# A change to a kernel

A Trainium2 kernel in raw Bass. Each change is traced through the code before it is run; then its result is given, and at the end why.

## The inputs

From the reference program:

~~~python
kernel_name = 'mk_seq_postln_d1_jaxref_r8_803af0'
_drawn_inputs = setup_inputs
def setup_inputs(seed: int=0):
    np.random.seed(seed)
    _w = jnp.asarray
    def _L0_attn_setup():
        import jax, jax.numpy as jnp
        import numpy as np
        NUM_HEADS = 16
        HIDDEN = 128
        HEAD_DIM = HIDDEN // NUM_HEADS
        def _rope_cos_sin(S, head_dim):
            inv = 1.0 / 10000.0 ** (jnp.arange(0, head_dim, 2, dtype=jnp.float32) / head_dim)
            t = jnp.arange(S, dtype=jnp.float32)
            ang = jnp.outer(t, inv)
            return (jnp.cos(ang), jnp.sin(ang))
        def _apply_rope(x, cos, sin):
            B, S, nh, hd = x.shape
            xr = x[..., 0::2]
            xi = x[..., 1::2]
            c = cos[None, :, None, :]
            s = sin[None, :, None, :]
            or_ = xr * c - xi * s
            oi_ = xr * s + xi * c
            return jnp.stack([or_, oi_], axis=-1).reshape(B, S, nh, hd)
        key = jax.random.key(seed)
        k1, k2, k3, k4, k5 = jax.random.split(key, 5)
        std = 1.0 / np.sqrt(HIDDEN)
        return {'x': jax.random.normal(k1, (2, 256, HIDDEN), dtype=jnp.float32), 'wq': jax.random.normal(k2, (HIDDEN, HIDDEN), dtype=jnp.float32) * std, 'wk': jax.random.normal(k3, (HIDDEN, HIDDEN), dtype=jnp.float32) * std, 'wv': jax.random.normal(k4, (HIDDEN, HIDDEN), dtype=jnp.float32) * std, 'wo': jax.random.normal(k5, (HIDDEN, HIDDEN), dtype=jnp.float32) * std}
    _L0_attn_in = _L0_attn_setup()
    def _L0_ffn_setup():
        import jax, jax.numpy as jnp
        import numpy as np
        key = jax.random.key(seed)
        kx, kw = jax.random.split(key)
        x = jax.random.normal(kx, (32, 512, 128), dtype=jnp.float32)
        weight = jax.random.normal(kw, (128, 128), dtype=jnp.float32) * 0.01
        return {'x': x, 'weight': weight}
    _L0_ffn_in = _L0_ffn_setup()
    _d = {'L0_attn_x': _L0_attn_in['x'], 'L0_attn_wq': _L0_attn_in['wq'], 'L0_attn_wk': _L0_attn_in['wk'], 'L0_attn_wv': _L0_attn_in['wv'], 'L0_attn_wo': _L0_attn_in['wo'], 'L0_ffn_weight': _L0_ffn_in['weight']}
    _x0 = _d['L0_attn_x']
    _d['L0_attn_x'] = jax.random.normal(jax.random.fold_in(jax.random.key(seed), 1), (16, 512, 128), dtype=_x0.dtype)
    del _x0
    return _d
def setup_inputs(seed=0):
    import zlib
    import numpy as np
    out = dict(_drawn_inputs(seed))
    spreads = {}
    factors = {}
    for name, (base, spread) in spreads.items():
        noise = np.random.default_rng([zlib.crc32(name.encode()), seed]).standard_normal(out[name].shape)
        drawn = base * np.exp(spread * noise) if base else spread * noise
        out[name] = jnp.asarray(drawn.astype(out[name].dtype))
    for name, factor in factors.items():
        out[name] = (out[name] * factor).astype(out[name].dtype)
    return out
~~~

## The kernel

This version passes the check below. Parts that the changes do not touch are left out, as marked.

~~~python
from contextlib import ExitStack
import concourse.bass as bass
import numpy as np
from concourse import mybir
from concourse.alu_op_type import AluOpType as ALU
BATCH, SEQ, D = 16, 512, 128
HEADS = 16
HD = D // HEADS
P = 128
HALF = P // 2
TILES = SEQ // P
GROUPS = 4
GH = HEADS // GROUPS
PAIRS = GH // 2
STAGES = BATCH * GROUPS
STEPS = TILES * PAIRS
EPS = 1e-5
SCALE = HD ** -0.5
TERMS_Q = [0, 1, 2, 0, 1, 0]
TERMS_K = [0, 0, 0, 1, 1, 2]
TERM_ROWS = len(TERMS_Q) * HD
MAX_ROW = TERM_ROWS
QK_ROWS = MAX_ROW + 3
MAXIMA = PAIRS * TILES
BATCH_DENS = HEADS * SEQ // P
LEAD = 16
BLOCK = 4
FIRST, LAST = -28, STAGES * STEPS + 9 * STEPS
SLOTS = 6
V_SLOTS = 4
RING = 4
T_BANKS = 3
def stage_of(at):
    return at // STEPS, at % STEPS
def score_step(at):
    s = at + LEAD
    return s if 0 <= s < STAGES * STEPS else None
def shifted_step(at):
    return at if 0 <= at < STAGES * STEPS else None
def batch_at(at, slot, step, first=0):
    b, rest = divmod(at - slot * STEPS - step, GROUPS * STEPS)
    return b if rest == 0 and first <= b < BATCH else None
def prepared_at(at, slot, step, early):
    if at == early:
        return 1
    return batch_at(at, slot, step, 2)
def stage_at(at, slot, step):
    m, rest = divmod(at - slot * STEPS - step, STEPS)
    return m if rest == 0 and 0 <= m < STAGES else None
def query_at(at):
    return prepared_at(at, -8, 4, -16)
def key_at(at):
    return prepared_at(at, -7, 0, -12)
def value_at(at):
    return prepared_at(at, -7, 4, -8)
def maxima_at(at):
    return stage_at(at, -1, 4)
def mixed_at(at):
    b = batch_at(at, 6, 4)
    return b if b != BATCH - 1 else None
def first_dens_at(at):
    return at == (STAGES - 1) * STEPS
def out_at(at, half):
    b = batch_at(at, 7 + half, 4 - 4 * half)
    return b if b != BATCH - 1 else None
def uses_before(kinds):
    before, count = [], {}
    for kind in kinds:
        before.append(count.get(kind, 0))
        count[kind] = count.get(kind, 0) + 1
    return before
def ring_uses():
    kinds = []
    for at in range(FIRST, LAST, BLOCK):
        if query_at(at) is not None or key_at(at) is not None:
            kinds.append("qk")
        if value_at(at) is not None:
            kinds.append("value")
        if mixed_at(at) is not None:
            kinds.append("mixed")
        if first_dens_at(at):
            kinds.append("dens")
        if out_at(at, 0) is not None or out_at(at, 1) is not None:
            kinds.append("out")
        for step in range(at, at + BLOCK):
            if score_step(step) is not None:
                kinds += ["score", "score"]
    return kinds
def shifted_uses():
    kinds = []
    for at in range(FIRST, LAST, BLOCK):
        if maxima_at(at) is not None:
            kinds.append("maxima")
        for step in range(at, at + BLOCK):
            if shifted_step(step) is not None:
                kinds += ["shifted", "shifted"]
    return kinds
def rope_table():
    import numpy as np
    inv = (np.float32(1.0) / np.power(np.float32(10000.0), np.arange(0, HD, 2, dtype=np.float32) / np.float32(HD))).astype(np.float32)
    ang = (np.arange(SEQ, dtype=np.float32)[None, :] * inv[:, None]).astype(np.float32)
    cos, sin = np.cos(ang).astype(np.float32), np.sin(ang).astype(np.float32)
    tab = np.zeros((2, HD // 2, HEADS, 2, SEQ), np.float32)
    tab[:, :, :, 0, :] = cos[None, :, None, :]
    tab[0, :, :, 1, :] = -sin[:, None, :]
    tab[1, :, :, 1, :] = sin[:, None, :]
    return tab.reshape(P, 2, SEQ)
def body(nc, x_t, wq_t, wk_t, wv_t, wo_rows, wo_last, den_rows, wf, rope_tab, ident_in, y_out):
    fp32, bf16 = mybir.dt.float32, mybir.dt.bfloat16
    ACT = mybir.ActivationFunctionType
    AX = mybir.AxisListType
    qk_scr = nc.dram_tensor("qk_scr", (2, 2, 8, HD, 2, GROUPS, PAIRS, SEQ), bf16, kind="Internal").ap()
    o_scr = nc.dram_tensor("o_scr", (2, 2, GH, 2, 16, SEQ), fp32, kind="Internal").ap()
    rcp_scr = nc.dram_tensor("rcp_scr", (HEADS, SEQ), fp32, kind="Internal").ap()
    with ExitStack() as ctx:
        def sb(name, shape, dt=fp32):
            return ctx.enter_context(nc.sbuf_tensor(name, shape, dt))
        def ps(name, shape):
            return ctx.enter_context(nc.psum_tensor(name, shape, fp32))
        def sem(name):
            return ctx.enter_context(nc.semaphore(name))
# ... lines 122 to 126 left out
        wf_pos = sb("wf_pos", [P, D])
        wf_neg = sb("wf_neg", [P, D])
        wf_sign = sb("wf_sign", [P, D])
        wf_plus = sb("wf_plus", [P, D])
        wf_cen = sb("wf_cen", [P, D])
        w_x = sb("w_x", [P, 2, D])
        cos_sin = sb("cos_sin", [P, 2, SEQ])
        ident = sb("ident", [P, P])
        ident_b = sb("ident_b", [P, P], bf16)
        zeros = sb("zeros", [P, SEQ], bf16)
        ones = sb("ones", [P, SEQ], bf16)
        minus_half = sb("minus_half", [P, TILES])
        x_all = sb("x_all", [P, BATCH, SEQ])
        qk_raw = sb("qk_raw", [P, 2, 2, SEQ])
        qk_swap = sb("qk_swap", [P, 2, 2, SEQ])
        rope_a = sb("rope_a", [P, SEQ])
        rope_b = sb("rope_b", [P, SEQ])
        rope_r = sb("rope_r", [P, SEQ])
        rope_rest = sb("rope_rest", [P, SEQ])
        first_a = sb("first_a", [P, SEQ])
# ... lines 147 to 150 left out
        v_nat = sb("v_nat", [P, 3, TILES, D])
        qk_slot = sb("qk_slot", [P, SLOTS, 2, PAIRS, SEQ], bf16)
        v_slot = sb("v_slot", [P, V_SLOTS, TILES, GH, 32])
        neg_max = sb("neg_max", [P, 3, 2, PAIRS, TILES])
        max_rest = sb("max_rest", [P, 2, MAXIMA])
        max_parts = sb("max_parts", [P, 2, 3, MAXIMA], bf16)
        max_t = sb("max_t", [6 * MAXIMA, 2, P], bf16)
        probs = sb("probs", [P, TILES, PAIRS, 2, SEQ])
        o_sum = sb("o_sum", [P, 2, SEQ])
        den = sb("den", [P, BATCH_DENS])
        den_rcp = sb("den_rcp", [P, BATCH_DENS])
        att = sb("att", [P, 2, SEQ])
        att_n = sb("att_n", [P, SEQ])
        mixed = sb("mixed", [P, SEQ])
# ... lines 165 to 191 left out
        rows_set = sem("rows_set")
# ... lines 193 to 196 left out
        o_out_done = [sem(f"o_out_done{n}") for n in range(2)]
        den_in_done = sem("den_in_done")
        rcp_out_done = sem("rcp_out_done")
        att_in_done = sem("att_in_done")
# ... lines 201 to 204 left out
        t_full = sem("t_full")
        s_full = sem("s_full")
        pv_done = sem("pv_done")
        maxima_full = sem("maxima_full")
# ... lines 209 to 217 left out
        z_read = sem("z_read")
        o_read = sem("o_read")
        w_read = sem("w_read")
        first_rope = sem("first_rope")
        s_read = sem("s_read")
        rcp_ready = sem("rcp_ready")
        sums_ready = sem("sums_ready")
        setup_g = sem("setup_g")
        signs_g = sem("signs_g")
        msplit = sem("msplit")
        rope = sem("rope")
        v_staged = sem("v_staged")
        att_ready = sem("att_ready")
# ... lines 231 to 237 left out
        last_tile_ready = sem("last_tile_ready")
        last_z_full = sem("last_z_full")
        last_z_read = sem("last_z_read")
        last_sq_ready = sem("last_sq_ready")
        last_sums_ready = sem("last_sums_ready")
        last_var_ready = sem("last_var_ready")
        last_rstd_ready = sem("last_rstd_ready")
        last_y_ready = sem("last_y_ready")
        FIRST_STEPS, ROPE_STEPS, MSPLIT_STEPS, NORM_STEPS = 7, 7, 4, 5
        SETUP_CONST, SETUP_ALL = 2, 9
        SIGN_STEPS = 5
        SPREAD = 3 * 16
        RING_KINDS, T_KINDS = ring_uses(), shifted_uses()
        RING_BEFORE, T_BEFORE = uses_before(RING_KINDS), uses_before(T_KINDS)
        def ring_banks(kind):
            return iter([n % RING for n, k in enumerate(RING_KINDS) if k == kind])
        def t_banks(kind):
            return iter([n % T_BANKS for n, k in enumerate(T_KINDS) if k == kind])
        def rope_count(b, side, steps):
            return ((b - 1) * 2 + side) * ROPE_STEPS + steps
        dens_bank = [n % RING for n, kind in enumerate(RING_KINDS) if kind == "dens"][0]
        last_dens_banks = [t_ps[:, t, 0:P] for t in range(T_BANKS)] + [o_ps[:, 0:P]]
        block = ctx.enter_context(nc.Block())
        @block.sync
        def _(sp):
            def spread(b, side):
                terms = (TERMS_Q, TERMS_K)[side]
                for at, k in ((0, 3), (3, 2), (5, 1)):
                    first = terms[at]
                    if terms[at:at + k] == list(range(first, first + k)):
                        src = parts[:, side, first:first + k, :]
                    else:
                        src = parts[:, side, first:first + 1, :].to_broadcast([P, k, SEQ])
                    sp.dma_start(qk_scr[b & 1, side, at:at + k].rearrange("t r h g u c -> (r h g u) t c"), src) \
                        .then_inc(spread_done[side], 16)
            def gather(m):
                b, g = divmod(m, GROUPS)
                if m == 0:
                    sp.wait_ge(rows_set, 4 * 16)
                if m >= SLOTS:
                    sp.wait_ge(t_full, (m - SLOTS + 1) * 2 * STEPS)
                for side in range(2):
                    sp.wait_ge(spread_done[side], (b + 1) * SPREAD)
                    for h in range(2):
                        sp.dma_start(qk_slot[HALF * h:HALF * h + HALF, m % SLOTS, side, :, :],
                                     qk_scr[b & 1, side, :, :, h, g, :, :].rearrange("t r u c -> (t r) u c")) \
                            .then_inc(gather_done[m % SLOTS], 16)
            sp.dma_start(x_all[:, 0, :], x_t[0]).then_inc(x_in[0], 16)
            sp.dma_start(wq[:, :], wq_t).then_inc(w_in[0], 16)
            sp.dma_start(cos_sin[:, 0, :], rope_tab[:, 0, :]).then_inc(table_in[0], 16)
            sp.dma_start(wk[:, :], wk_t).then_inc(w_in[1], 16)
            sp.dma_start(cos_sin[:, 1, :], rope_tab[:, 1, :]).then_inc(table_in[1], 16)
            sp.dma_start(wv[:, :], wv_t).then_inc(w_in[2], 16)
            sp.wait_ge(setup_g, SETUP_CONST)
            for par in range(2):
                for side, const in ((0, zeros), (1, ones)):
                    sp.dma_start(qk_scr[par, side, 6:8].rearrange("t r h g u c -> (r h g u) t c"),
                                 const[:, :].unsqueeze(1).to_broadcast([P, 2, SEQ])).then_inc(rows_set, 16)
            sp.dma_start(x_all[:, 1, :], x_t[1]).then_inc(x_in[1], 16)
            sp.dma_start(ident[:, :], ident_in).then_inc(ident_done, 16)
            for dst, src in ((wf_in, wf), (wo, wo_rows)):
                sp.dma_start(dst[:, :], src).then_inc(wf_wo_in, 16)
            for side in range(2):
                sp.wait_ge(first_rope, (side + 1) * 2 * FIRST_STEPS)
                spread(0, side)
            for at in range(FIRST, LAST):
                if (b := prepared_at(at, -7, 2, -11)) is not None:
                    sp.wait_ge(qk_read, b * 2)
                    if b > 2:
                        sp.wait_ge(rope, rope_count(b - 2, 1, 2))
                    for half in range(2):
                        sp.dma_start(qk_swap[HALF * half:HALF * half + HALF, b % 2, :, :],
                                     qk_raw[HALF - HALF * half:P - HALF * half, b % 2, :, :]) \
                            .then_inc(swap_done[b % 2], 16)
                if (m := stage_at(at, -1, 5)) is not None:
                    sp.wait_ge(maxima_read, m + 1)
                    for h in range(2):
                        sp.dma_start(
                            qk_slot[HALF * h + MAX_ROW:HALF * h + QK_ROWS, m % SLOTS, 0, :, :]
                            .rearrange("p u (t c) -> p (u t) c", t=TILES),
                            max_t[3 * MAXIMA * h:3 * MAXIMA * h + 3 * MAXIMA, m % 2, :],
                        ).then_inc(mrow_done[m % 2], 16)
                if (m := stage_at(at, 1, 5)) is not None and m % 2 == 1 and m < STAGES - GROUPS:
                    j, b = m // 2, m // GROUPS
                    sp.wait_ge(o_read, j + 1)
                    if j % 2 == 0 and b >= 2:
                        sp.wait_ge(den_in_done, (b - 1) * 16)
                        sp.wait_ge(att_in_done, (b - 1) * 32)
                    sp.dma_start(o_scr[b & 1, j % 2].rearrange("j a r c -> (j a r) c"), o_sum[:, j % 2, :]) \
                        .then_inc(o_out_done[j % 2], 16)
                if (b := batch_at(at, 5, 0)) is not None and b < BATCH - 1:
                    for n in range(2):
                        sp.wait_ge(o_out_done[n], (b + 1) * 16)
                    if b:
                        sp.wait_ge(rcp_ready, b)
                        sp.wait_ge(att_ready, b)
                    sp.dma_start(den[:, :], o_scr[b & 1, :, :, :, HD, :].rearrange("q j a (e f) -> (q j a) e f", f=BATCH_DENS)) \
                        .then_inc(den_in_done, 16)
                    sp.dma_start(att[:, 0, :], o_scr[b & 1, :, :, :, 0:HD, :].rearrange("q j a d c -> d (q j a) c")) \
                        .then_inc(att_in_done, 16)
                if (b := batch_at(at, 5, 2)) is not None and b < BATCH - 1:
                    sp.wait_ge(rcp_ready, b + 1)
                    if b:
                        sp.wait_ge(att_in_done, b * 32)
                    sp.dma_start(rcp_scr.rearrange("q (e f) -> (q e) f", f=BATCH_DENS), den_rcp[:, :]) \
                        .then_inc(rcp_out_done, 16)
                if (b := batch_at(at, 5, 4)) is not None and b < BATCH - 1:
                    sp.wait_ge(rcp_out_done, (b + 1) * 16)
                    sp.dma_start(att[:, 1, :], rcp_scr.unsqueeze(0).to_broadcast([HD, HEADS, SEQ])) \
                        .then_inc(att_in_done, 16)
                if (b := prepared_at(at, -5, 6, 6)) is not None:
                    sp.wait_ge(rope, rope_count(b, 1, ROPE_STEPS))
                    if b >= 2:
                        sp.wait_ge(s_full, (b - 1) * GROUPS * 2 * STEPS)
                    for side in range(2):
                        spread(b, side)
                if (m := stage_at(at, -4, 7)) is not None:
                    gather(m)
                if (b := batch_at(at, 9, 1)) is not None and b < BATCH - 1:
                    sp.wait_ge(norm, (b + 1) * NORM_STEPS)
                    sp.dma_start(y_out[b].rearrange("(t p) d -> p t d", p=P), y[:, b % 2, :, :]) \
                        .then_inc(y_out_done[b % 2], 16)
                if (b := batch_at(at, -10, 7, 2)) is not None and b > 4:
                    sp.dma_start(x_all[:, b, :], x_t[b]).then_inc(x_in[b], 16)
                if at in (-22, -20, -18):
                    b = (at + 26) // 2
                    sp.dma_start(x_all[:, b, :], x_t[b]).then_inc(x_in[b], 16)
                if at == -16:
                    sp.dma_start(w_out[:, :, :], wo_last).then_inc(last_w_in, 16)
                    sp.dma_start(den_sel[:, :], den_rows).then_inc(last_w_in, 16)
            for half in range(2):
                ts = slice(2 * half, 2 * half + 2)
                sp.wait_ge(last_y_ready, 2 * half + 2)
                sp.dma_start(y_out[BATCH - 1].rearrange("(t p) d -> p t d", p=P)[:, ts, :], y[:, 1, ts, :]) \
                    .then_inc(y_out_done[1], 16)
            sp.wait_ge(y_out_done[0], BATCH // 2 * 16)
            sp.wait_ge(y_out_done[1], (BATCH // 2 + 1) * 16)
        @block.tensor
        def _(pe):
            uses = iter(range(len(RING_KINDS)))
            t_uses = iter(range(len(T_KINDS)))
            read = {"score": s_read, "qk": qk_read, "value": v_read, "mixed": mixed_read, "dens": last_rcp_ready,
                    "out": z_read}
            def ring_bank(kind):
                n = next(uses)
                assert RING_KINDS[n] == kind
                if n >= RING:
                    last = RING_KINDS[n - RING]
                    pe.wait_ge(read[last], RING_BEFORE[n - RING] + (2 if last == "value" else 1))
                return n % RING
            def t_bank(kind):
                n = next(t_uses)
                assert T_KINDS[n] == kind
                if n >= T_BANKS:
                    pe.wait_ge(p_ready if T_KINDS[n - T_BANKS] == "shifted" else maxima_read, T_BEFORE[n - T_BANKS] + 1)
                return n % T_BANKS
            def shifted_scores(step, h):
                m, k = stage_of(step)
                c, u = divmod(k, PAIRS)
                bank = t_bank("shifted")
                if k == 0:
                    pe.wait_ge(mrow_done[m % 2], (m // 2 + 1) * 32)
                rows = slice(HALF * h, HALF * h + QK_ROWS)
                pe.matmul(t_ps[:, bank, :], qk_slot[rows, m % SLOTS, 1, u, P * c:P * c + P],
                          qk_slot[rows, m % SLOTS, 0, u, :], start=True, stop=True).then_inc(t_full, 1)
            def scores(step, h):
                m, k = stage_of(step)
                c, u = divmod(k, PAIRS)
                if k == 0:
                    pe.wait_ge(gather_done[m % SLOTS], (m // SLOTS + 1) * 64)
                rows = slice(HALF * h, HALF * h + TERM_ROWS)
                pe.matmul(r_ps[:, ring_bank("score"), :], qk_slot[rows, m % SLOTS, 0, u, P * c:P * c + P],
                          qk_slot[rows, m % SLOTS, 1, u, :], start=True, stop=True).then_inc(s_full, 1)
            def weighted_values(chunk):
                if not 0 <= chunk < STAGES * TILES:
                    return
                m, c = divmod(chunk, TILES)
                if c == 0:
# ... lines 416 to 419 left out
                    if m % 2 == 0 and m:
                        pe.wait_ge(o_read, m // 2)
                pe.wait_ge(p_ready, (m * TILES + c + 1) * GH)
                for j in range(GH):
# ... lines 424 to 426 left out
            def projected(b, w):
                bank = ring_bank("qk")
                if w is wq:
                    pe.wait_ge(x_in[b], 16)
                if w is wq and b == 1:
                    pe.wait_ge(first_rope, 2 * FIRST_STEPS + 4)
                pe.matmul(r_ps[:, bank, :], w[:, :], x_all[:, b, :], start=True, stop=True).then_inc(qk_full, 1)
            def values(b):
                bank = ring_bank("value")
                for t in range(TILES):
                    mm = pe.matmul(r_ps[:, bank, P * t:P * t + P], x_all[:, b, P * t:P * t + P], wv[:, :],
                                   start=True, stop=True)
                mm.then_inc(v_full, 1)
            def transposed_maxima(m):
                bank = t_bank("maxima")
                pe.wait_ge(msplit, (m + 1) * MSPLIT_STEPS)
                pe.transpose(t_ps[0:6 * MAXIMA, bank, 0:P // 2].bitcast(bf16),
                             max_parts[:, :, :, :].rearrange("p h a m -> p (h a m)"), ident_b[:, :]).then_inc(maxima_full, 1)
            def mixed_heads(b):
                bank = ring_bank("mixed")
                pe.wait_ge(att_ready, b + 1)
                pe.matmul(r_ps[:, bank, :], wo[:, :], att_n[:, :], start=True, stop=True).then_inc(mixed_full, 1)
            def first_dens():
                bank = ring_bank("dens")
                pe.wait_ge(o_read, STAGES // 2 - 1)
                pe.matmul(r_ps[:, bank, :], den_sel[:, :], o_sum[:, 0, :], start=True, stop=True).then_inc(last_dens_full, 1)
            def last_x(t):
                pe.matmul(r_ps[:, t, 0:2 * D], x_all[:, BATCH - 1, P * t:P * t + P], w_x[:, :, :].rearrange("p a d -> p (a d)"),
                          start=True, stop=False)
            def last_heads(t, q):
                if q == 1 and t == 0:
                    pe.wait_ge(last_tile_ready, 1)
                else:
                    pe.wait_ge(last_att_ready, 1 + q * t)
                mm = pe.matmul(r_ps[:, t, 0:2 * D], last_att[:, q, P * t:P * t + P], w_last[:, q, :],
                               start=False, stop=(q == 1))
                if q == 1:
                    mm.then_inc(last_z_full, 1)
            def layer_out(b, half):
                bank = ring_bank("out")
                if half == 0:
                    pe.wait_ge(x_mixed_ready, b + 1)
                for i in range(2):
                    ts = slice(P * (2 * half + i), P * (2 * half + i) + P)
                    mm = pe.matmul(r_ps[:, bank, 2 * D * i:2 * D * i + 2 * D], x_mixed[:, ts],
                                   w_x[:, :, :].rearrange("p a d -> p (a d)"), start=True, stop=True)
                mm.then_inc(z_full, 1)
            pe.wait_ge(x_in[0], 16)
            for side, w in enumerate((wq, wk)):
                pe.wait_ge(w_in[side], 16)
                pe.matmul(r_ps[:, 2 * side, :], w[:, :], x_all[:, 0, :], start=True, stop=True).then_inc(first_full, 1)
                for half in range(2):
                    mm = pe.matmul(r_ps[HALF * half:HALF * half + HALF, 2 * side + 1, :],
                                   w[:, HALF - HALF * half:P - HALF * half], x_all[:, 0, :], start=True, stop=True)
                mm.then_inc(first_full, 1)
            pe.wait_ge(w_in[2], 16)
# ... lines 483 to 485 left out
            def score(step, h):
                if score_step(step) is not None:
                    scores(score_step(step), h)
            def shifted(step, h):
                if shifted_step(step) is not None:
                    shifted_scores(step, h)
            for at in range(FIRST, LAST, BLOCK):
                if (n := maxima_at(at)) is not None:
                    if n == 0:
                        pe.wait_ge(setup_g, SETUP_ALL)
                    transposed_maxima(n)
                if (b := query_at(at)) is not None:
                    projected(b, wq)
                if (b := key_at(at)) is not None:
                    projected(b, wk)
                if (b := value_at(at)) is not None:
                    values(b)
                if (b := mixed_at(at)) is not None:
                    mixed_heads(b)
                if first_dens_at(at):
                    first_dens()
                for half in range(2):
                    if (b := out_at(at, half)) is not None:
                        layer_out(b, half)
                late = (at - BLOCK) // PAIRS
                shifted(at, 1)
                score(at, 0)
# ... lines 513 to 535 left out
                if at == -4:
# ... lines 537 to 541 left out
                    mm.then_inc(w_full, 1)
            pe.wait_ge(s_read, STAGES * STEPS * 2)
            pe.wait_ge(z_read, 2 * (BATCH - 1))
            pe.wait_ge(last_rcp_ready, 1)
            last_x(0)
            last_x(1)
            pe.wait_ge(o_read, STAGES // 2)
            for t in range(TILES):
                pe.matmul(last_dens_banks[t], den_sel[:, :], o_sum[:, 1, P * t:P * t + P], start=True, stop=True) \
# ... lines 551 to 562 left out
        def _(act):
# ... lines 564 to 566 left out
            def exp(step, h):
                m, k = stage_of(step)
                c, u = divmod(k, PAIRS)
                act.wait_ge(t_full, 2 * step + 2 - h)
                if k % PAIRS == 0 and m:
                    act.wait_ge(pv_done, (m - 1) * TILES + c + 1)
                act.activation(probs[:, c, u, h, :], t_ps[:, next(shifted_banks), :], ACT.Exp, scale=SCALE).then_inc(p_ready, 1)
            act.wait_ge(first_v_full, 1)
            act.copy(v_nat[:, 0, :, :], o_ps[:, :].rearrange("p (t d) -> p t d", d=D)).then_inc(v_read, 1)
            for at in range(FIRST, LAST, BLOCK):
# ... lines 577 to 582 left out
                for side, b in enumerate((query_at(at), key_at(at))):
                    if b is not None:
                        act.wait_ge(qk_full, (b - 1) * 2 + side + 1)
                        if b > 2:
                            act.wait_ge(rope, rope_count(b - 2, 1, 2))
                            act.wait_ge(swap_done[b % 2], ((b - 1) // 2) * 32)
                        act.copy(qk_raw[:, b % 2, side, :], r_ps[:, next(qk_banks), :]).then_inc(qk_read, 1)
                if (b := value_at(at)) is not None:
                    act.wait_ge(v_full, b)
                    if b >= 3:
                        act.wait_ge(v_staged, (b - 2) * GROUPS)
                    act.copy(v_nat[:, b % 3, :, :], r_ps[:, next(value_banks), :].rearrange("p (t d) -> p t d", d=D)) \
                        .then_inc(v_read, 1)
# ... lines 596 to 611 left out
                if (m := stage_at(at, 2, 0)) is not None and m % 2 == 0:
                    j = m // 2
                    act.wait_ge(pv_done, (m + 2) * TILES)
                    if j >= 2:
                        act.wait_ge(o_out_done[j % 2], j // 2 * 16)
                    act.copy(o_sum[:, j % 2, :], o_ps[:, :]).then_inc(o_read, 1)
                if shifted_step(at + BLOCK - 1) is not None:
                    exp(at + BLOCK - 1, 1)
# ... lines 620 to 631 left out
        def _(dve):
# ... lines 633 to 657 left out
            def score_maxima(step):
                m, k = stage_of(step)
                c, u = divmod(k, PAIRS)
                if k == 0 and m >= 3:
                    dve.wait_ge(msplit, (m - 2) * MSPLIT_STEPS)
                for h in range(2):
                    dve.wait_ge(s_full, 2 * step + h + 1)
                    dve.tensor_reduce(neg_max[:, m % 3, h, u, c:c + 1], r_ps[:, next(score_banks), :],
                                      AX.X, ALU.max, negate=True).then_inc(s_read, 1)
            for side in range(2):
                for step in range(FIRST_STEPS):
                    for half in range(2):
                        first_batch(side, step, half)
            for at in range(FIRST, LAST):
                if (step := score_step(at)) is not None:
                    score_maxima(step)
                if first_dens_at(at):
                    dve.wait_ge(last_dens_full, 1)
                    dve.reciprocal(last_rcp[:, 0, :], r_ps[:, dens_bank, :]).then_inc(last_rcp_ready, 1)
                if (b := batch_at(at, 5, 1)) is not None and b < BATCH - 1:
                    dve.wait_ge(den_in_done, (b + 1) * 16)
                    if b:
                        dve.wait_ge(rcp_out_done, b * 16)
                    dve.reciprocal(den_rcp[:, :], den[:, :]).then_inc(rcp_ready, 1)
                for half in range(2):
                    if (b := batch_at(at, 8, 4 * half)) is not None and b < BATCH - 1:
                        dve.wait_ge(sq_ready, 2 * b + half + 1)
                        if b:
                            dve.wait_ge(norm, (b - 1) * NORM_STEPS + 2)
# ... lines 687 to 690 left out
            for t in range(TILES):
                dve.wait_ge(last_dens_full, t + 2)
                dve.reciprocal(last_rcp[:, 1, P * t:P * t + P], last_dens_banks[t]).then_inc(last_rcp_ready, 1)
                if t == 0:
                    dve.wait_ge(last_rcp_ready, 2)
                    dve.tensor_tensor(last_att[:, 1, 0:P], o_sum[:, 1, 0:P], last_rcp[:, 1, 0:P], ALU.mult) \
                        .then_inc(last_tile_ready, 1)
            for half in range(2):
# ... lines 699 to 710 left out
                dve.tensor_tensor(last_var[:, 2, ts], last_var[:, 0, ts], last_var[:, 1, ts], ALU.add) \
                    .then_inc(last_var_ready, 1)
            dve.wait_ge(y_out_done[1], (BATCH // 2 - 1) * 16)
            for half in range(2):
                dve.wait_ge(last_rstd_ready, half + 1)
                for t in (2 * half, 2 * half + 1):
                    dve.tensor_scalar(y[:, 1, t, :], last_z[:, t, 0, :], last_rstd[:, t:t + 1], None, ALU.mult) \
                        .then_inc(last_y_ready, 1)
        @block.gpsimd
        def _(pool):
            pool.memset(zeros[:, :].bitcast(fp32), 0.0).then_inc(setup_g, 1)
            ones2 = float(np.array([0x3F803F80], np.uint32).view(np.float32)[0])
            pool.memset(ones[:, :].bitcast(fp32), ones2).then_inc(setup_g, 1)
            pool.memset(minus_half[:, :], -0.5).then_inc(setup_g, 1)
            pool.memset(v_slot[:, :, :, :, :], 0.0).then_inc(setup_g, 1)
            pool.wait_ge(setup_g, 4)
            for n in range(V_SLOTS):
                at = 16 * (n % 2) + HD
                pool.memset(v_slot[:, n, :, :, at:at + 1], 1.0).then_inc(setup_g, 1)
            pool.wait_ge(ident_done, 16)
            pool.tensor_copy(ident_b[:, :], ident[:, :]).then_inc(setup_g, 1)
            pool.wait_ge(setup_g, SETUP_ALL)
            pool.tensor_scalar(w_x[:, 1, :], ident[:, :], -1.0 / D, None, ALU.add).then_inc(signs_g, 1)
            pool.wait_ge(wf_wo_in, 2 * 16)
            pool.tensor_scalar(wf_pos[:, :], wf_in[:, :], 0.0, None, ALU.is_gt).then_inc(signs_g, 1)
# ... lines 736 to 742 left out
            def rotate(b, side, step):
                if step >= 2:
                    pool.wait_ge(rope, rope_count(b, side, step))
                if step == 0:
                    pool.wait_ge(qk_read, (b - 1) * 2 + side + 1)
                    op = pool.tensor_tensor(rope_a[:, :], qk_raw[:, b % 2, side, :], cos_sin[:, 0, :], ALU.mult)
                elif step == 1:
                    pool.wait_ge(swap_done[b % 2], (b + 1) // 2 * 32)
                    op = pool.tensor_tensor(rope_b[:, :], qk_swap[:, b % 2, side, :], cos_sin[:, 1, :], ALU.mult)
                elif step == 2:
                    op = pool.tensor_tensor(rope_r[:, :], rope_a[:, :], rope_b[:, :], ALU.add)
                elif step == 3:
                    pool.wait_ge(spread_done[side], b * SPREAD)
                    op = pool.tensor_copy(parts[:, side, 0, :], rope_r[:, :])
                elif step == 4:
                    op = pool.tensor_tensor(rope_rest[:, :], rope_r[:, :], parts[:, side, 0, :], ALU.subtract)
                elif step == 5:
                    op = pool.tensor_copy(parts[:, side, 1, :], rope_rest[:, :])
                else:
                    op = pool.tensor_tensor(parts[:, side, 2, :], rope_rest[:, :], parts[:, side, 1, :], ALU.subtract)
                op.then_inc(rope, 1)
            def split_maxima(m):
                maxima = neg_max[:, m % 3, :, :, :].rearrange("p h u t -> p h (u t)")
                pool.wait_ge(s_read, (m + 1) * 2 * STEPS)
                if m:
                    pool.wait_ge(maxima_full, m)
# ... lines 769 to 776 left out
            def stage_values(m):
                b, g = divmod(m, GROUPS)
                pool.wait_ge(v_read, b + 1)
                if m >= V_SLOTS:
                    pool.wait_ge(pv_done, (m - V_SLOTS + 1) * TILES)
                first = 16 * (m % 2)
                pool.tensor_copy(v_slot[:, m % V_SLOTS, :, :, first:first + HD],
                                 v_nat[:, b % 3, :, 32 * g:32 * g + 32].rearrange("p t (j d) -> p t j d", d=HD)) \
                    .then_inc(v_staged, 1)
            def normalise(b):
# ... lines 787 to 796 left out
                pool.tensor_tensor(y[:, b % 2, :, :], z[:, :, 0, :],
                                   rstd[:, :].unsqueeze(2).to_broadcast([P, TILES, D]), ALU.mult).then_inc(norm, 1)
            for at in range(FIRST, LAST):
                if (m := stage_at(at, -1, 2)) is not None:
                    split_maxima(m)
                if (m := stage_at(at, -1, 0)) is not None:
                    stage_values(m)
                for side in range(2):
                    for step in range(ROPE_STEPS):
                        if (b := prepared_at(at, -7 + (5 + side * ROPE_STEPS + step) // STEPS, (5 + side * ROPE_STEPS + step) % STEPS,
                                                  -8 + side * ROPE_STEPS + step)) is not None:
                            rotate(b, side, step)
                if (b := batch_at(at, 5, 7)) is not None and b < BATCH - 1:
                    pool.wait_ge(att_in_done, (b + 1) * 32)
                    if b:
                        pool.wait_ge(mixed_full, b)
                    pool.tensor_tensor(att_n[:, :], att[:, 0, :], att[:, 1, :], ALU.mult).then_inc(att_ready, 1)
                if (b := batch_at(at, 6, 6)) is not None and b < BATCH - 1:
                    pool.wait_ge(mixed_read, b + 1)
                    if b:
                        pool.wait_ge(z_full, 2 * b)
                    pool.tensor_tensor(x_mixed[:, :], mixed[:, :], x_all[:, b, :], ALU.add).then_inc(x_mixed_ready, 1)
                for half in range(2):
                    if (b := batch_at(at, 7 + half, 6 - 4 * half)) is not None and b < BATCH - 1:
                        pool.wait_ge(z_read, 2 * b + half + 1)
                        if b:
                            pool.wait_ge(sums_ready, 2 * (b - 1) + half + 1)
                        zs = z[:, 2 * half:2 * half + 2, :, :].rearrange("p t a d -> p (t a d)")
                        pool.tensor_tensor(sq[:, 2 * half:2 * half + 2, :, :].rearrange("p t a d -> p (t a d)"), zs, zs,
                                           ALU.mult).then_inc(sq_ready, 1)
                if (b := batch_at(at, 8, 6)) is not None and b < BATCH - 1:
                    normalise(b)
                if at == (STAGES - 1) * STEPS + 5:
                    pool.wait_ge(last_rcp_ready, 1)
                    pool.tensor_tensor(last_att[:, 0, :], o_sum[:, 0, :], last_rcp[:, 0, :], ALU.mult).then_inc(last_att_ready, 1)
            for t in range(1, TILES):
                pool.wait_ge(last_rcp_ready, t + 2)
                pool.tensor_tensor(last_att[:, 1, P * t:P * t + P], o_sum[:, 1, P * t:P * t + P],
                                   last_rcp[:, 1, P * t:P * t + P], ALU.mult).then_inc(last_att_ready, 1)
            for half in range(2):
# ... lines 837 to 840 left out
def kernel(**inputs):
# ... lines 842 to 844 left out
    def rows_of_qk(w):
        w = w.reshape(GROUPS, PAIRS, 2, HD // 2, 2, D).transpose(4, 3, 2, 0, 1, 5).reshape(D, D)
        return np.ascontiguousarray(w.T)
    a = {k: np.asarray(v) for k, v in inputs.items()}
    wo_rows = a["L0_attn_wo"].T.reshape(2, 2, GH, HD, D).transpose(3, 0, 2, 1, 4).reshape(D, D)
    heads_last = np.zeros((D, 2, GH, 2, 16), np.float32)
    heads_last[..., 0:HD] = wo_rows.reshape(HD, 2, GH, 2, D).transpose(4, 1, 2, 3, 0)
    den_rows = np.zeros((P, P), np.float32)
# ... lines 853 to 866 left out
    args = [nc.dram_tensor(k, v.shape, mybir.dt.from_np(v.dtype), kind="ExternalInput").ap() for k, v in arrays.items()]
    out = nc.dram_tensor("y_out", (BATCH, SEQ, D), mybir.dt.float32, kind="ExternalOutput").ap()
# ... lines 869 to 872 left out
~~~

## The check

Each version is built for the chip and then run in the instruction-level simulator with its race detector on. The run must end, and the outputs must be finite and agree with the reference within bounds. A version can fail by a data race, a semaphore race, a deadlock, NaN or inf, wrong values, a read of memory that it has not written, or a refusal by the build. The simulator fills memory that was never written with NaN and refuses most reads of bytes that still belong to an earlier tile.

## Change 1, to the kernel above

~~~diff
--- before.py
+++ after.py
@@ -30,6 +30,7 @@
 V_SLOTS = 4
 RING = 4
 T_BANKS = 3
+ROPE_AT = [6, 7, 8, 11, 12, 13, 15, 16, 17, 19, 20, 21, 22, 23]
 def stage_of(at):
     return at // STEPS, at % STEPS
 def score_step(at):
@@ -109,7 +110,7 @@
     fp32, bf16 = mybir.dt.float32, mybir.dt.bfloat16
     ACT = mybir.ActivationFunctionType
     AX = mybir.AxisListType
-    qk_scr = nc.dram_tensor("qk_scr", (2, 2, 8, HD, 2, GROUPS, PAIRS, SEQ), bf16, kind="Internal").ap()
+    qk_scr = nc.dram_tensor("qk_scr", (2, 2, 6, HD, 2, GROUPS, PAIRS, SEQ), bf16, kind="Internal").ap()
     o_scr = nc.dram_tensor("o_scr", (2, 2, GH, 2, 16, SEQ), fp32, kind="Internal").ap()
     rcp_scr = nc.dram_tensor("rcp_scr", (HEADS, SEQ), fp32, kind="Internal").ap()
     with ExitStack() as ctx:
@@ -133,8 +134,7 @@
         cos_sin = sb("cos_sin", [P, 2, SEQ])
         ident = sb("ident", [P, P])
         ident_b = sb("ident_b", [P, P], bf16)
-        zeros = sb("zeros", [P, SEQ], bf16)
-        ones = sb("ones", [P, SEQ], bf16)
+        ones = sb("ones", [3, PAIRS * SEQ], bf16)
         minus_half = sb("minus_half", [P, TILES])
         x_all = sb("x_all", [P, BATCH, SEQ])
         qk_raw = sb("qk_raw", [P, 2, 2, SEQ])
@@ -244,7 +244,7 @@
         last_rstd_ready = sem("last_rstd_ready")
         last_y_ready = sem("last_y_ready")
         FIRST_STEPS, ROPE_STEPS, MSPLIT_STEPS, NORM_STEPS = 7, 7, 4, 5
-        SETUP_CONST, SETUP_ALL = 2, 9
+        SETUP_CONST, SETUP_ALL = 1, 8
         SIGN_STEPS = 5
         SPREAD = 3 * 16
         RING_KINDS, T_KINDS = ring_uses(), shifted_uses()
@@ -272,14 +272,12 @@
                         .then_inc(spread_done[side], 16)
             def gather(m):
                 b, g = divmod(m, GROUPS)
-                if m == 0:
-                    sp.wait_ge(rows_set, 4 * 16)
                 if m >= SLOTS:
                     sp.wait_ge(t_full, (m - SLOTS + 1) * 2 * STEPS)
                 for side in range(2):
                     sp.wait_ge(spread_done[side], (b + 1) * SPREAD)
                     for h in range(2):
-                        sp.dma_start(qk_slot[HALF * h:HALF * h + HALF, m % SLOTS, side, :, :],
+                        sp.dma_start(qk_slot[HALF * h:HALF * h + TERM_ROWS, m % SLOTS, side, :, :],
                                      qk_scr[b & 1, side, :, :, h, g, :, :].rearrange("t r u c -> (t r) u c")) \
                             .then_inc(gather_done[m % SLOTS], 16)
             sp.dma_start(x_all[:, 0, :], x_t[0]).then_inc(x_in[0], 16)
@@ -289,10 +287,9 @@
             sp.dma_start(cos_sin[:, 1, :], rope_tab[:, 1, :]).then_inc(table_in[1], 16)
             sp.dma_start(wv[:, :], wv_t).then_inc(w_in[2], 16)
             sp.wait_ge(setup_g, SETUP_CONST)
-            for par in range(2):
-                for side, const in ((0, zeros), (1, ones)):
-                    sp.dma_start(qk_scr[par, side, 6:8].rearrange("t r h g u c -> (r h g u) t c"),
-                                 const[:, :].unsqueeze(1).to_broadcast([P, 2, SEQ])).then_inc(rows_set, 16)
+            for h in range(2):
+                sp.dma_start(qk_slot[HALF * h + MAX_ROW:HALF * h + QK_ROWS, :, 1, :, :].rearrange("p n u c -> p n (u c)"),
+                             ones[:, :].unsqueeze(1).to_broadcast([3, SLOTS, PAIRS * SEQ])).then_inc(rows_set, 16)
             sp.dma_start(x_all[:, 1, :], x_t[1]).then_inc(x_in[1], 16)
             sp.dma_start(ident[:, :], ident_in).then_inc(ident_done, 16)
             for dst, src in ((wf_in, wf), (wo, wo_rows)):
@@ -301,6 +298,18 @@
                 sp.wait_ge(first_rope, (side + 1) * 2 * FIRST_STEPS)
                 spread(0, side)
             for at in range(FIRST, LAST):
+                if (b := batch_at(at, 5, 1)) is not None and b < BATCH - 1:
+                    sp.wait_ge(rcp_ready, b + 1)
+                    if b:
+                        sp.wait_ge(att_in_done, b * 32)
+                    sp.dma_start(rcp_scr.rearrange("q (e f) -> (q e) f", f=BATCH_DENS), den_rcp[:, :]) \
+                        .then_inc(rcp_out_done, 16)
+                if (b := prepared_at(at, -4, 1, 6)) is not None:
+                    sp.wait_ge(rope, rope_count(b, 1, ROPE_STEPS))
+                    if b >= 2:
+                        sp.wait_ge(s_full, (b - 1) * GROUPS * 2 * STEPS)
+                    for side in range(2):
+                        spread(b, side)
                 if (b := prepared_at(at, -7, 2, -11)) is not None:
                     sp.wait_ge(qk_read, b * 2)
                     if b > 2:
@@ -309,6 +318,18 @@
                         sp.dma_start(qk_swap[HALF * half:HALF * half + HALF, b % 2, :, :],
                                      qk_raw[HALF - HALF * half:P - HALF * half, b % 2, :, :]) \
                             .then_inc(swap_done[b % 2], 16)
+                if (m := stage_at(at, 1, 4)) is not None and m % 2 == 1 and m < STAGES - GROUPS:
+                    j, b = m // 2, m // GROUPS
+                    sp.wait_ge(o_read, j + 1)
+                    if j % 2 == 0 and b >= 2:
+                        sp.wait_ge(den_in_done, (b - 1) * 16)
+                        sp.wait_ge(att_in_done, (b - 1) * 32)
+                    sp.dma_start(o_scr[b & 1, j % 2].rearrange("j a r c -> (j a r) c"), o_sum[:, j % 2, :]) \
+                        .then_inc(o_out_done[j % 2], 16)
+                if (b := batch_at(at, 5, 4)) is not None and b < BATCH - 1:
+                    sp.wait_ge(rcp_out_done, (b + 1) * 16)
+                    sp.dma_start(att[:, 1, :], rcp_scr.unsqueeze(0).to_broadcast([HD, HEADS, SEQ])) \
+                        .then_inc(att_in_done, 16)
                 if (m := stage_at(at, -1, 5)) is not None:
                     sp.wait_ge(maxima_read, m + 1)
                     for h in range(2):
@@ -317,15 +338,7 @@
                             .rearrange("p u (t c) -> p (u t) c", t=TILES),
                             max_t[3 * MAXIMA * h:3 * MAXIMA * h + 3 * MAXIMA, m % 2, :],
                         ).then_inc(mrow_done[m % 2], 16)
-                if (m := stage_at(at, 1, 5)) is not None and m % 2 == 1 and m < STAGES - GROUPS:
-                    j, b = m // 2, m // GROUPS
-                    sp.wait_ge(o_read, j + 1)
-                    if j % 2 == 0 and b >= 2:
-                        sp.wait_ge(den_in_done, (b - 1) * 16)
-                        sp.wait_ge(att_in_done, (b - 1) * 32)
-                    sp.dma_start(o_scr[b & 1, j % 2].rearrange("j a r c -> (j a r) c"), o_sum[:, j % 2, :]) \
-                        .then_inc(o_out_done[j % 2], 16)
-                if (b := batch_at(at, 5, 0)) is not None and b < BATCH - 1:
+                if (b := batch_at(at, 4, 6)) is not None and b < BATCH - 1:
                     for n in range(2):
                         sp.wait_ge(o_out_done[n], (b + 1) * 16)
                     if b:
@@ -335,28 +348,12 @@
                         .then_inc(den_in_done, 16)
                     sp.dma_start(att[:, 0, :], o_scr[b & 1, :, :, :, 0:HD, :].rearrange("q j a d c -> d (q j a) c")) \
                         .then_inc(att_in_done, 16)
-                if (b := batch_at(at, 5, 2)) is not None and b < BATCH - 1:
-                    sp.wait_ge(rcp_ready, b + 1)
-                    if b:
-                        sp.wait_ge(att_in_done, b * 32)
-                    sp.dma_start(rcp_scr.rearrange("q (e f) -> (q e) f", f=BATCH_DENS), den_rcp[:, :]) \
-                        .then_inc(rcp_out_done, 16)
-                if (b := batch_at(at, 5, 4)) is not None and b < BATCH - 1:
-                    sp.wait_ge(rcp_out_done, (b + 1) * 16)
-                    sp.dma_start(att[:, 1, :], rcp_scr.unsqueeze(0).to_broadcast([HD, HEADS, SEQ])) \
-                        .then_inc(att_in_done, 16)
-                if (b := prepared_at(at, -5, 6, 6)) is not None:
-                    sp.wait_ge(rope, rope_count(b, 1, ROPE_STEPS))
-                    if b >= 2:
-                        sp.wait_ge(s_full, (b - 1) * GROUPS * 2 * STEPS)
-                    for side in range(2):
-                        spread(b, side)
-                if (m := stage_at(at, -4, 7)) is not None:
-                    gather(m)
-                if (b := batch_at(at, 9, 1)) is not None and b < BATCH - 1:
+                if (b := batch_at(at, 9, 6)) is not None and b < BATCH - 1:
                     sp.wait_ge(norm, (b + 1) * NORM_STEPS)
                     sp.dma_start(y_out[b].rearrange("(t p) d -> p t d", p=P), y[:, b % 2, :, :]) \
                         .then_inc(y_out_done[b % 2], 16)
+                if (m := stage_at(at, -4, 7)) is not None:
+                    gather(m)
                 if (b := batch_at(at, -10, 7, 2)) is not None and b > 4:
                     sp.dma_start(x_all[:, b, :], x_t[b]).then_inc(x_in[b], 16)
                 if at in (-22, -20, -18):
@@ -674,7 +671,7 @@
                 if first_dens_at(at):
                     dve.wait_ge(last_dens_full, 1)
                     dve.reciprocal(last_rcp[:, 0, :], r_ps[:, dens_bank, :]).then_inc(last_rcp_ready, 1)
-                if (b := batch_at(at, 5, 1)) is not None and b < BATCH - 1:
+                if (b := batch_at(at, 4, 7)) is not None and b < BATCH - 1:
                     dve.wait_ge(den_in_done, (b + 1) * 16)
                     if b:
                         dve.wait_ge(rcp_out_done, b * 16)
@@ -718,12 +715,11 @@
                         .then_inc(last_y_ready, 1)
         @block.gpsimd
         def _(pool):
-            pool.memset(zeros[:, :].bitcast(fp32), 0.0).then_inc(setup_g, 1)
             ones2 = float(np.array([0x3F803F80], np.uint32).view(np.float32)[0])
             pool.memset(ones[:, :].bitcast(fp32), ones2).then_inc(setup_g, 1)
             pool.memset(minus_half[:, :], -0.5).then_inc(setup_g, 1)
             pool.memset(v_slot[:, :, :, :, :], 0.0).then_inc(setup_g, 1)
-            pool.wait_ge(setup_g, 4)
+            pool.wait_ge(setup_g, 3)
             for n in range(V_SLOTS):
                 at = 16 * (n % 2) + HD
                 pool.memset(v_slot[:, n, :, :, at:at + 1], 1.0).then_inc(setup_g, 1)
@@ -803,10 +799,10 @@
                     stage_values(m)
                 for side in range(2):
                     for step in range(ROPE_STEPS):
-                        if (b := prepared_at(at, -7 + (5 + side * ROPE_STEPS + step) // STEPS, (5 + side * ROPE_STEPS + step) % STEPS,
-                                                  -8 + side * ROPE_STEPS + step)) is not None:
+                        n = side * ROPE_STEPS + step
+                        if (b := prepared_at(at, -7, ROPE_AT[n], -8 + n)) is not None:
                             rotate(b, side, step)
-                if (b := batch_at(at, 5, 7)) is not None and b < BATCH - 1:
+                if (b := batch_at(at, 6, 1)) is not None and b < BATCH - 1:
                     pool.wait_ge(att_in_done, (b + 1) * 32)
                     if b:
                         pool.wait_ge(mixed_full, b)
~~~

### Trace

1. The hunks, in order.
   - `ROPE_AT`: new list of 14 step offsets.
   - `qk_scr`: the term axis goes from 8 to 6.
   - `zeros` is removed. `ones` becomes `[3, PAIRS * SEQ]` bf16.
   - `SETUP_CONST, SETUP_ALL`: 2, 9 become 1, 8.
   - `gather`: the `rows_set` wait is removed, and the destination has 48 rows instead of 64.
   - Constant rows: four DMAs into `qk_scr` become two DMAs into `qk_slot[48:51]` and `[112:115]`, side 1, still incrementing `rows_set`.
   - SP loop: the `rcp_scr` store moves to (5,1), the spread to (-4,1), `o_scr` to (1,4), the `den`/`att` loads to (4,6), the `y_out` store to (9,6). The blocks are reordered.
   - DVE: the reciprocal of `den` moves to (4,7).
   - Pool: one memset goes, `wait_ge(setup_g, 4)` becomes 3, rotates follow `ROPE_AT`, `att_n` moves to (6,1).

2. Shapes of the scratch and the gather. `spread` writes `at:at + k` for (0,3), (3,2), (5,1), so terms 0..5, which fits 6. The gather source `(t r) u c` is 48 x 2 x 512 and the destination is 48 x 2 x 512. `scores` reads `HALF * h + TERM_ROWS`, i.e. 48 rows, all gathered. The shapes agree.

3. Shape of the ones DMA. The destination `[3, 6, 1024]` has u and c adjacent, so `(u c)` merges. The source is `ones[:, :].unsqueeze(1).to_broadcast([3, 6, 1024])`. Dim 0 alone steps partitions on both sides, and a source may repeat. The memset covers `[3, 512]` as fp32, which is all of `ones`. Six slots times two halves are filled on side 1. Legal.

4. Who supplies rows 48..50 for `shifted_scores`? It reads `slice(HALF * h, HALF * h + QK_ROWS)`, 51 rows. On side 0, rows 48..50 come from the `max_t` DMA, covered by `mrow_done[m % 2]`. On side 1 they used to come from the gather, covered by `gather_done`. Now the gather stops at row 47, and the only writers are the two new DMAs with `.then_inc(rows_set, 16)`. The values are right: ones stay in all six slots, since nothing later overwrites them.

5. Which wait covers that write? The removed lines were `if m == 0: sp.wait_ge(rows_set, 4 * 16)`. No added line waits on `rows_set`, and no printed line of PE does. For step 0, `shifted_scores` has `pe.wait_ge(mrow_done[0], 32)`; `scores` earlier has `pe.wait_ge(gather_done[0], 64)`. Both semaphores are raised by other DMAs.

6. Could a chain order it anyway? SP issues the ones DMAs, then spreads, then gather(0) at at = -25. SP waits before gather(0) for `first_rope` and `spread_done`, neither raised by the ones DMAs. `setup_g` >= 1 orders the memset before the DMA, not the DMA before its reader. The `max_t` chain goes scores, DVE maxima, Pool split, transpose, DMA; none of these reads rows 48..50 of side 1. The remaining link is the shared SP queue. The Trainium skill on DMA bandwidth and descriptors says two DMAs through one queue are not ordered by it and that the author's ordering is the completion semaphore. It also says an increment is a strongly ordered write landing after earlier writes of that SDMA engine. The ones DMA has 3 partitions, so k = 3, and a 48-partition gather has k = 16; on silicon that could cover it. No wait on this DMA's own completion exists, however. The left-out lines are unchanged; had one waited for the old total of 64 it would now hang at 32, and no printed line suggests it. The write and the PE read are unordered by any semaphore.

7. `setup_g` count: ones 1, `minus_half` 2, `v_slot` 3, four column memsets 7, `ident_b` 8. `SETUP_ALL` = 8 matches, and the wait for 3 covers `v_slot`. `SETUP_CONST` = 1 is met by the first Pool memset, which is `ones`. Whether a left-out line names `zeros` or a literal count cannot be seen.

8. Rotates. For b = 2, Pool runs at 64 - 56 + 6 = 14 through 31; the spread follows at 33 and gather(8) at 39. For b = 15 these are 430..447, 449, 455. For b = 1 the early times are -8..5, spread 6, gather(4) 7. Step 1 (at 32b - 49) waits for `swap_done`, issued at 32b - 54. Step 3 waits for `b * SPREAD`; the spread of b - 1 went out at 32b - 63. No cycle there.

9. Does the later spread still guard `qk_scr[b & 1]`? It waits `s_full` for `(b - 1) * GROUPS * 2 * STEPS`: all scores of batch b - 2, which themselves waited for its gathers. For b = 2 that is 64 increments, issued by PE by at = 15, before 33. Held.

10. Output chain for batch b, in times beyond 32b. ACT copies `o_sum` at 32, `o_scr` goes out at 36, `den` and `att[:, 0]` come in at 38, DVE reciprocal 39, `rcp_scr` 41, `att[:, 1]` 44, `att_n` 49, PE `mixed` at 52. Each wait looks backward. At 38 SP also wants `rcp_ready` >= b and `att_ready` >= b, raised at 7 and 17. The maxima row DMA at 37 needs the transpose at 36 and the split at 34, not the reciprocal at 39. DVE blocking at 39 needs only SP at 38, so no ring of waits forms.

11. Mixed increments on `att_in_done`. `rcp_scr` store b waits for `b * 32` while `att[:, 0]` of b may already have incremented. That load was issued only after `att_ready` >= b, and Pool had then seen `b * 32` complete, so the value is already reached. The `o_scr` store at 32b + 20 waits for `(b - 1) * 32`, reached before batch b - 1's loads went out. These close.

12. `y_out` store b at 32b + 78 follows `normalise` at 32b + 70; the same slot is normalised again at 32b + 134. For b = 14 it is 526, inside `LAST` = 584. The final counts 8 * 16 and 9 * 16 are unchanged.

13. Weighing. The schedule moves are consistent and the values would be finite and right when timing is kind, since the ones DMA is issued long before step 0. The fault is that `rows_set` has lost its only printed waiter, while PE now reads directly the SBUF rows those DMAs write. A race detector should meet it at the first shifted matmul, whatever the timing. The doubt is whether queue order plus `gather_done` is accepted as an ordering. The forecast is a data race on `qk_slot` rows 48..50 and 112..114, side 1.

Verdict before the run: it fails with a data race (chance of passing: 22 in 100).

### Result

The version failed with a semaphore race.

~~~text
SemaphoreRace: The program ends on core 0 but no engine of the core is ordered after these semaphore increments. Wait for each on core 0 before the program ends (a plain Pool drain also waits for Pool's own DMAs):
  semaphore $123 rows_set: SP (I-59) (incremented it to 16), SP (I-60) (incremented it to 32)
~~~

## Trying a fix

Steps 4, 5 and 13 found it: SP's two ones DMAs raise `rows_set` to 16 and 32 (I-59, I-60), and nothing waits. A wait for 32 on PE before step 0's shifted matmul orders both the increments and the read of side 1's constant rows.

~~~diff
--- before.py
+++ after.py
@@ -393,4 +393,6 @@
                 c, u = divmod(k, PAIRS)
                 bank = t_bank("shifted")
+                if step == 0:
+                    pe.wait_ge(rows_set, 2 * 16)
                 if k == 0:
                     pe.wait_ge(mrow_done[m % 2], (m // 2 + 1) * 32)
~~~

Two DMAs of 16 give exactly 32, and PE, the only reader of those rows, waits before its first shifted matmul, so all six slots are covered. SP issues both DMAs after `setup_g` reaches 1, which needs nothing from PE, so no deadlock follows. The remaining risk is a second fault among the moved output-chain blocks or a left-out line that the end-of-program message hid; the printed waits close, so passing is likely. Chance of passing: 88 in 100.

The patched version passed the check.

The run confirms that waiting for 32 removes the race at program end; the patched version was not run on a chip. The message of the failed run names no access to the rows, so neither run shows that their read was unordered before. The wait is a true completion wait, cures the fault and gives up no part of the change. The `m == 0` branch in `gather`, with the total corrected to 32, is another place.

## Why change 1 failed

The message itself supplies the deciding rule: some engine must be ordered after each DMA's increment before the program ends. Before the change, SP waited for all four constant-row DMAs ahead of gather(0). That one wait both consumed the increments and put the constant rows before every gather, so `gather_done` on PE followed them.

On a chip, by the Trainium skill on DMA, a three-row HWDGE copy uses the lowest three SDMA engines and a 48-row gather uses all 16. Each engine's semaphore write lands after that engine's earlier writes. The PE wait for `gather_done` at 64 therefore likely covers both the constant rows and the increments, and only the checker objects. Not run on a chip. The same skill makes the DMA's own completion semaphore the author's ordering, so the dependence is fragile.

The trace in hindsight. Step 5 found the real defect. Step 6 then said "The write and the PE read are unordered by any semaphore", although it had just set down a chain that likely orders them: k = 3 against k = 16, with PE's wait on `gather_done` before the first shifted matmul. It put that chain aside because the DMA's own completion is never awaited, without asking what the checker says of an increment that nobody awaits.

Step 13 carried this into the forecast of a data race at the first shifted matmul, while the message names no memory access and reports the state at program end. Step 13 had already noted that `rows_set` has no printed waiter. Asking whether any engine is ordered after its two increments before the program ends would have named the kind of failure, a fault that no timing removes. The schedule arithmetic of steps 8, 10 and 12 holds.

To carry over. When a change removes a wait but keeps or moves the DMAs that increment its semaphore, check that some engine is still ordered after all of those increments before the program ends, for example by a wait for the full count or, for Pool's own DMAs, by a plain Pool drain. A DMA's increment that no engine is ordered after is a semaphore race here, even where other completions may order the data.
